# A change to a kernel

A Trainium2 kernel in raw Bass. Each change is traced through the code before it is run; then its result is given, and at the end why.

## The kernel

This version passes the check below. Parts that the changes do not touch are left out, as marked.

~~~python
import math
from contextlib import ExitStack
import numpy as np
import concourse.bass as bass
from concourse import mybir
F32 = mybir.dt.float32
F32R = mybir.dt.float32r
BF16 = mybir.dt.bfloat16
I32 = mybir.dt.int32
U8 = mybir.dt.uint8
ALU = mybir.AluOpType
ACT = mybir.ActivationFunctionType
AX = mybir.AxisListType
P = 128
D = 512
DC = D // P
HEADS = 16
HD = D // HEADS
# ... lines 19 to 21 left out
EXPERTS = 16
RANK = 32
TOK = 512
TJ = TOK // P
LN_EPS = 1e-5
GS_EPS = 1e-8
# ... lines 28 to 34 stand in the diff
SIN_MAX = 3.1415925
class Parts:
    pass
def after(eng, sem, n):
    if not isinstance(n, int) or n > 0:
        eng.wait_ge(sem, n)
def shape_constants():
    half = D // 2
    freqs = np.exp(np.arange(half, dtype=np.float32) * np.float32(-math.log(10000.0) / (half - 1)))
    out = np.zeros((P, C_COLS), np.float32)
# ... lines 45 to 51 stand in the diff
def rounds(eng, last, batch_of, first_full, last_full, emit):
    n = 0
    while n <= last:
        end = n
        while first_full <= n and end + 1 <= last_full and batch_of(end + 1) == batch_of(n):
            end += 1
        if end > n:
            with eng.Fori(n, end + 1) as i:
# ... lines 60 to 63 left out
class Chain:
    def __init__(self, eng, sem, base):
        self.eng, self.sem, self.base, self.n = eng, sem, base, 0
    def __call__(self, ins):
        self.n += 1
        ins.then_inc(self.sem, 1)
        self.eng.wait_ge(self.sem, self.base + self.n)
def setup_stage(nc, net, em):
    B = net.B
    with ExitStack() as ctx:
        def sb(name, shape, dt=F32):
            return ctx.enter_context(nc.sbuf_tensor(name, shape, dt))
        def sem(name):
            return ctx.enter_context(nc.semaphore(name))
        consts = net.consts
# ... lines 79 to 111 left out
        def _(sp):
            sp.dma_start(consts[:], net.given["shape_consts"]).then_inc(s_small, 16)
            sp.dma_start(ints[:, 0, :], rows(net.given["t_step"])).then_inc(s_small, 16)
            sp.dma_start(ints[:, 1, :], rows(net.given["domain"])).then_inc(s_small, 16)
# ... lines 116 to 124 left out
        def _(act):
# ... lines 126 to 130 left out
        def _(dve):
# ... lines 132 to 134 left out
            ident = consts[:, C_IDENT:C_IDENT + P]
# ... lines 136 to 180 left out
            for b in range(B):
# ... lines 182 to 188 left out
                for e in range(EXPERTS):
                    to = net.exp_w[:, b, :] if e == EXPERTS - 1 else wacc[:]
                    link(v.scalar_tensor_tensor(to, experts[:, e, :], hotv[:, b, e:e + 1], wacc[:], ALU.mult, ALU.add))
            for n in range(2 * B):
                b, k = divmod(n, 2)
                dve.wait_ge(s_ada, n + 1)
                to = net.ada_scale[:, b, :] if k == 0 else net.ada_shift[:, b, :]
# ... lines 196 to 201 left out
        def _(pe):
# ... lines 203 to 211 left out
def embed_weights(nc, ctx):
    def sb(name, shape, dt=F32):
        return ctx.enter_context(nc.sbuf_tensor(name, shape, dt))
# ... lines 215 to 225 left out
    em.bv = sb("em_bv", [P, D])
    em.x_in = sb("em_x_in", [P, TJ, D])
    em.gs = [sb(f"em_gs{i}", [P, 2, DC, RANK + 1]) for i in range(2)]
    em.s_x = ctx.enter_context(nc.semaphore("em_x_in_done"))
    em.s_w = ctx.enter_context(nc.semaphore("em_weights_in"))
    em.n_w = 14
    return em
def load_embed_weights(sp, net, em):
    xv = net.given["x"].rearrange("b (t j p) d -> (b t) p j d", j=TJ, p=P)
    sp.dma_start(em.x_in[:], xv[0]).then_inc(em.s_x, 16)
    sp.dma_start(em.down[:], net.given["down_WT"].rearrange("(c p) a -> p c a", p=P)).then_inc(em.s_w, 16)
    sp.dma_start(em.down_b[:], net.given["down_b"].rearrange("(p a) -> p a", a=1)).then_inc(em.s_w, 16)
    sp.dma_start(em.up[:], net.given["up_WT"]).then_inc(em.s_w, 16)
    for to, v in ((em.up_b, net.given["up_b"]), (em.gamma, net.given["ln_gamma"]), (em.beta, net.given["ln_beta"]), (em.bv, net.given["bv"])):
        sp.dma_start(to[:], rows(v)).then_inc(em.s_w, 16)
    for m, w in enumerate((net.given["U"], net.given["V"])):
        sp.dma_start(em.gs[0][:, m, :, 0:RANK], w.rearrange("(c p) r -> p c r", p=P)).then_inc(em.s_w, 16)
    for to, w in ((em.wq, net.given["Wq"]), (em.wk, net.given["Wk"]), (em.wv, net.given["Wv"])):
        sp.dma_start(to[:], w.rearrange("(c p) n -> p c n", p=P)).then_inc(em.s_w, 16)
    for k, v in enumerate((net.given["bq"], net.given["bk"])):
        sp.dma_start(em.bqk[:, k, :], v).then_inc(em.s_w, 16)
def embed_stage(nc, net, em):
    B, S = net.B, net.S
    NB = S // TOK
    NT = B * NB
    with ExitStack() as ctx:
        def sb(name, shape, dt=F32):
            return ctx.enter_context(nc.sbuf_tensor(name, shape, dt))
        def sem(name):
            return ctx.enter_context(nc.semaphore(name))
# ... lines 256 to 258 left out
        down_b, bqk, up_b, gamma, beta, bv = em.down_b, em.bqk, em.up_b, em.gamma, em.beta, em.bv
# ... lines 260 to 262 left out
        hid = sb("em_hid", [P, TOK])
        hid2 = sb("em_hid2", [P, TOK])
        res = sb("em_res", [P, TJ, D])
        x1_t = sb("em_x1_t", [P, DC, TOK])
# ... lines 267 to 273 stand in the diff
        rstd = sb("em_rstd", [P, TJ])
        gs_row = sb("em_gs_columns", [P, 2, DC, P])
        gs_norm = sb("em_gs_norms", [P, 4])
        half_of = sb("em_half", [P, 2])
# ... lines 278 to 286 left out
        ps_t = [ctx.enter_context(nc.psum_tensor(f"em_ps_t{i}", [P, 512], F32)) for i in range(4)]
        ps_m = [ctx.enter_context(nc.psum_tensor(f"em_ps_m{i}", [P, 512], F32)) for i in range(4)]
# ... lines 289 to 294 left out
        s_exp = sem("em_expert_done")
# ... lines 296 to 302 left out
        s_v_out = sem("em_v_ready")
# ... lines 304 to 312 left out
        s_qk_st = [sem(f"em_{a}_stored") for a in "qk"]
        s_v_st = sem("em_v_stored")
# ... lines 315 to 326 left out
        def drive(eng, emit):
            rounds(eng, NT, batch_of, 2, NT - 2, emit)
        block = ctx.enter_context(nc.Block())
        @block.sync
# ... lines 331 to 337 stand in the diff
                    sp.wait_ge(s_xup, n + 1)
                    sp.wait_ge(s_xt, 4 * n + 4)
                    sp.dma_start(x_in[:], xv[n + 1]).then_inc(s_x, 16)
                if n0 >= 1:
                    sp.wait_ge(s_x0, 8 * p + 8)
                    sp.dma_start(x1v[p], res[:]).then_inc(s_x1_st, 16)
                    for k, (hi, lo) in enumerate(((net.q_hi, net.q_lo), (net.k_hi, net.k_lo))):
                        sp.wait_ge(s_split, 8 * p + 4 * k + 4)
                        for to, frm in ((hi, qk_hi), (lo, qk_lo)):
# ... lines 347 to 353 stand in the diff
            sp.wait_ge(s_qk_st[1], 32 * NT)
            sp.wait_ge(s_v_st, 16 * NT)
        @block.tensor
        def _(pe):
            ident = net.consts[:, C_IDENT:C_IDENT + P]
            pe.wait_ge(s_w, 16 * n_w)
            def emit(n, n0, b):
# ... lines 361 to 371 left out
                if n0 >= 1:
                    for c in range(DC):
                        pe.wait_ge(s_x0, 8 * p + 8)
                        pe.wait_ge(s_xt_out, 4 * p + c + 1)
                        for j in range(TJ):
                            last = pe.transpose(ps_t[c][:, j * P:(j + 1) * P], res[:, j, c * P:(c + 1) * P], ident)
                        last.then_inc(s_x1t, 1)
                if n0 < NT:
# ... lines 380 to 386 left out
                    if n0 >= 2:
                        pe.wait_ge(s_v_out, 4 * (n - 2) + 4)
# ... lines 389 to 393 left out
                    pe.matmul(ps_m[1][:], net.exp_w[:, b, :], hid[:], start=True, stop=True).then_inc(s_exp, 1)
                    pe.wait_ge(s_hid2, n + 1)
                    for j in range(TJ):
                        pe.matmul(ps_m[j][:], hid2[:, j * P:(j + 1) * P], up[:], start=True, stop=True).then_inc(s_up, 1)
# ... lines 398 to 447 left out
        def _(act):
            act.wait_ge(s_w, 16 * n_w)
            def emit(n, n0, b):
# ... lines 451 to 467 left out
                if n0 >= 1:
                    for k in range(2):
                        for c in range(DC):
# ... lines 471 to 474 left out
                            act.activation(qk32[:, g % 2, :], ps_m[c][:], ACT.Identity,
                                           bias=bqk[:, k, c:c + 1]).then_inc(s_qk32, 1)
            drive(act, emit)
        @block.gpsimd
        def _(pool):
# ... lines 480 to 520 left out
        def _(dve):
# ... lines 522 to 529 left out
            def emit(n, n0, b):
                p = n - 1
                link = Chain(dve, s_link, n * 2 * (TJ + 1))
                def gs_turn(turn):
                    if n0 < 1:
                        return
                    for k in range(turn * per_turn, (turn + 1) * per_turn):
                        i = p * per_round + k
                        src, to = gs[k % 2], gs[(k + 1) % 2]
# ... lines 539 to 554 left out
                def splits(g0):
                    if n0 < 1:
                        return
                    for g in (g0, g0 + 1):
# ... lines 559 to 565 left out
                        v.scalar_tensor_tensor(qk_lo[:, k, c, :], frm, factor, qk_hi[:, k, c, :].bitcast(F32),
                                               ALU.mult, ALU.subtract).then_inc(s_split, 1)
# ... lines 568 to 577 left out
                def scaled(half):
                    factor = gamma[:] if half == 0 else net.ada_scale[:, b, :]
                    dve.wait_ge(s_rs, 2 * n + half + 1)
                    for j in range(TJ):
                        link(v.tensor_scalar(res[:, j, :], res[:, j, :], mv[:, j, 0:1], rstd[:, j:j + 1],
                                             ALU.subtract, ALU.mult))
                        v.tensor_tensor(res[:, j, :], res[:, j, :], factor, ALU.mult).then_inc(s_n1, 1)
                if n0 < NT:
                    dve.wait_ge(s_exp, n + 1)
                    if n0 >= 1:
                        dve.wait_ge(s_up, 4 * n)
                    v.tensor_scalar(hid2[:], ps_m[1][:], net.exp_bias[:, b:b + 1], None, ALU.add).then_inc(s_hid2, 1)
                    dve.wait_ge(s_xup, n + 1)
                    for j in range(TJ):
# ... lines 592 to 595 left out
                        v.tensor_tensor(res[:, j, :], ps_m[j][:], x_up[:, j, :], ALU.add).then_inc(s_res, 1)
# ... lines 597 to 610 left out
                splits(6)
                gs_turn(3)
                if n0 >= 1:
                    for j in range(TJ):
# ... lines 615 to 621 stand in the diff
                    (net.basis[:].rearrange("p c r -> p (c r)"), ps_t[0][:, 0:DC * RANK])]
            for n, (to, frm) in enumerate(ends):
                dve.wait_ge(s_end, n + 1)
                v.tensor_copy(to, frm).then_inc(s_end_out, 1)
# ... lines 626 to 979 stand in the diff
    NT = B * NB
    with ExitStack() as ctx:
        def sb(name, shape, dt=F32):
            return ctx.enter_context(nc.sbuf_tensor(name, shape, dt))
        def sem(name):
            return ctx.enter_context(nc.semaphore(name))
# ... lines 986 to 1011 left out
        ps_m = [ctx.enter_context(nc.psum_tensor(f"ff_ps_m{i}", [P, 512], F32)) for i in range(4)]
# ... lines 1013 to 1051 left out
        def _(sp):
            cxv = net.ctx.rearrange("(t j p) d -> t p j d", j=TJ, p=P)
# ... lines 1054 to 1064 left out
            def emit(n, n0, b):
                if n0 >= 2:
                    sp.wait_ge(s_f_out, n - 1)
                    sp.dma_start(fv[n - 2], feats[:]).then_inc(s_f_st, 16)
                if n0 < NT - 1:
                    sp.wait_ge(s_ct, 4 * n + 4)
                    sp.dma_start(cx[:], cxv[n + 1]).then_inc(s_cx, 16)
                    sp.wait_ge(s_res, 4 * n + 4)
                    sp.dma_start(x1[:], x1v[n + 1]).then_inc(s_x1, 16)
                if n0 >= 1 and n0 <= NT:
                    sp.wait_ge(s_x3, 4 * n)
                    sp.dma_start(x3v[n - 1], x3[:]).then_inc(s_x3_st, 16)
# ... lines 1077 to 1080 left out
        def _(pe):
            ident = net.consts[:, C_IDENT:C_IDENT + P]
# ... lines 1083 to 1167 left out
        def _(act):
# ... lines 1169 to 1213 left out
            def emit(n, n0, b):
                front, middle, tail = n0 < NT, 1 <= n0 <= NT, n0 >= 2
                if middle:
                    if n0 >= 2:
                        pool.wait_ge(s_x3, 4 * (n - 1))
                    pool.tensor_tensor(x2[:], res[:], b2[:].unsqueeze(1).broadcast_to([P, TJ, D]),
                                       ALU.add).then_inc(s_x2, 1)
                if front:
                    link = Chain(pool, s_plink, 3 + n)
                    pool.wait_ge(s_x1, 16 * (n + 1))
                    pool.tensor_tensor(x1[:], x1[:], bo[:].unsqueeze(1).broadcast_to([P, TJ, D]),
                                       ALU.add).then_inc(s_x1b, 1)
                    pool.wait_ge(s_mv, n + 1)
                    link(pool.tensor_tensor(rstd[:], mv[:, :, 1], eps[:], ALU.add))
                    pool.tensor_tensor(rstd[:], rstd[:], minus_half[:], ALU.pow).then_inc(s_rs, 1)
                    for j in range(TJ):
                        pool.wait_ge(s_n, 4 * n + j + 1)
                        pool.tensor_tensor(hn[:, j, :], hn[:, j, :], beta2[:], ALU.add).then_inc(s_hn, 1)
                if middle:
                    for j in range(TJ):
                        pool.wait_ge(s_x3, 4 * (n - 1) + j + 1)
                        pool.tensor_tensor(net.sums[:, b, :], net.sums[:, b, :], x3[:, j, :], ALU.add).then_inc(s_acc, 1)
                        pool.wait_ge(s_acc, 4 * (n - 1) + j + 1)
# ... lines 1237 to 1285 left out
def output_stage(nc, net):
    B, S = net.B, net.S
    NB = S // TOK
    GH = D // 4
# ... lines 1290 to 1292 left out
    with ExitStack() as ctx:
        def sb(name, shape, dt=F32):
            return ctx.enter_context(nc.sbuf_tensor(name, shape, dt))
        def sem(name):
            return ctx.enter_context(nc.semaphore(name))
# ... lines 1298 to 1318 left out
        s_pool = sem("ou_pooled_done")
# ... lines 1320 to 1332 left out
        def _(sp):
# ... lines 1334 to 1348 left out
            def store(m, more):
                for i in range(BUFS):
                    sp.wait_ge(s_y, (BUFS * m + i) * TJ + TJ + C_Y)
                    sp.dma_start(ov[BUFS * m + i], x3[i][:]).then_inc(s_out[i], 16)
                if more:
                    for i in range(BUFS):
                        sp.wait_ge(s_out[i], 16 * m + 16)
                        load(BUFS * (m + 1) + i, i)
# ... lines 1357 to 1364 left out
        def _(pe):
# ... lines 1366 to 1371 left out
            last.then_inc(s_pool, 1)
# ... lines 1373 to 1388 left out
        def _(act):
# ... lines 1390 to 1392 left out
            act.activation(act_in[:], ps_g[2][:, 0:B], ACT.Sigmoid, bias=gb2[:, 0:1]).then_inc(s_sig, 1)
        @block.vector
        def _(dve):
            v = nc.vector
            link = Chain(dve, s_dve, 0)
            v.nop().then_inc(s_y, C_Y)
# ... lines 1399 to 1402 left out
            link(v.tensor_tensor(resp[RANK:RANK + 1, :], resp[RANK:RANK + 1, :], extra[RANK:RANK + 1, :], ALU.add))
            dve.wait_ge(s_pool, 1)
            v.tensor_scalar(pooled[:].rearrange("p c b -> p (c b)"), ps_g[0][:, 0:DC * B], 1.0 / S, None,
                            ALU.mult).then_inc(s_pl, 1)
            dve.wait_ge(s_h1, 1)
            link(v.tensor_scalar(h1[:], ps_g[1][:, 0:B], gb1[:, 0:1], 0.0, ALU.add, ALU.max))
            v.tensor_scalar(h1[:], h1[:], gw2[:, 0:1], None, ALU.mult).then_inc(s_hr, 1)
            dve.wait_ge(s_sig, 2)
            link(v.tensor_tensor(strength[:], act_in[:], mod[:], ALU.mult))
            for b in range(B):
                last = v.tensor_scalar(resp_s[:, b, :], resp[:], strength[0:RANK + 1, b:b + 1], None, ALU.mult)
            last.then_inc(s_rs, 1)
            with dve.Fori(0, TURNS) as m:
                for i in range(BUFS):
                    dve.wait_ge(s_x3[i], 16 * m + 16)
                    for j in range(TJ):
                        dve.wait_ge(s_r, (BUFS * m + i) * TJ + j + 1)
                        v.tensor_tensor(x3[i][:, j, :], ps_r[j][:], x3[i][:, j, :], ALU.add).then_inc(s_y, 1)
def build_program(nc, t, out):
    B, S = t["x"].shape[0], t["x"].shape[1]
    def scratch(name, shape, dt=F32):
        return nc.dram_tensor(name, shape, dt, kind="Internal").ap()
    with ExitStack() as ctx:
        def sb(name, shape, dt=F32):
            return ctx.enter_context(nc.sbuf_tensor(name, shape, dt))
        net = Parts()
        net.B = B
        net.S = S
# ... lines 1431 to 1437 stand in the diff
        net.q_hi = scratch("q_hi", [D, B * S])
        net.q_lo = scratch("q_lo", [D, B * S])
        net.k_hi = scratch("k_hi", [D, B * S])
        net.k_lo = scratch("k_lo", [D, B * S])
        net.consts = sb("consts", [P, C_COLS])
        net.ident_bf = sb("ident_bf", [P, P], BF16)
        net.rot_c = sb("rot_c", [P, B, D])
        net.rot_s = sb("rot_s", [P, B, D])
        net.ada_scale = sb("ada_scale", [P, B, D])
        net.ada_shift = sb("ada_shift", [P, B, D])
        net.exp_w = sb("exp_w", [P, B, P])
        net.exp_bias = sb("exp_bias", [P, B])
        net.basis = sb("basis", [P, DC, RANK])
        net.sums = sb("sums", [P, B, D])
# ... lines 1452 to 1458 left out
def layout(inputs):
    a = {k: np.asarray(v) for k, v in inputs.items()}
    def flip(m):
        return np.ascontiguousarray(m.T)
# ... lines 1463 to 1496 left out
~~~

## The check

Each version is built for the chip and then run in the instruction-level simulator with its race detector on. The run must end, and the outputs must be finite and agree with the reference within bounds. A version can fail by a data race, a semaphore race, a deadlock, NaN or inf, wrong values, a read of memory that it has not written, or a refusal by the build. The simulator fills memory that was never written with NaN and refuses most reads of bytes that still belong to an earlier tile.

## Change 1, to the kernel above

~~~diff
--- before.py
+++ after.py
@@ -28,7 +28,7 @@
 MASKED = -1.0e38
 MAX_FLOOR = -3.0e37
 C_FREQ, C_IOTA, C_IDENT, C_STACK = 0, 2, 2 + EXPERTS, 2 + EXPERTS + P
-C_COLS = C_STACK + HD
+C_COLS = C_STACK + 2 * HD
 TWO_PI_HI, TWO_PI_MID = 6.28125, 0.0019350051879882812
 TWO_PI_LO = 2 * math.pi - TWO_PI_HI - TWO_PI_MID
 ROUND_MAGIC = 12582912.0
@@ -45,7 +45,7 @@
     out[:, C_FREQ:C_FREQ + 2] = freqs.astype(np.float32).reshape(2, P).T
     out[:, C_IOTA:C_IOTA + EXPERTS] = np.arange(EXPERTS, dtype=np.float32)
     out[:, C_IDENT:C_IDENT + P] = np.eye(P, dtype=np.float32)
-    out[:, C_STACK:C_STACK + HD] = np.tile(np.eye(HD, dtype=np.float32), (P // HD, 1))
+    out[:, C_STACK:C_STACK + 2 * HD] = np.tile(np.eye(2 * HD, dtype=np.float32), (2, 1))
     return out
 def rows(ap, n=P):
     return ap.rearrange("(a n) -> a n", a=1).broadcast_to([n, ap.shape[0]])
@@ -267,7 +267,7 @@
         qk32 = sb("em_qk32", [P, 2, TOK])
         qk_hi = sb("em_qk_hi", [P, 2, DC, TOK], F32R)
         qk_lo = sb("em_qk_lo", [P, 2, DC, TOK], F32R)
-        v_out = sb("em_v_out", [P, TJ, D])
+        v_out = sb("em_v_out", [P, HEADS, TJ, HD])
         stats = sb("em_stats", [P, TJ, 6])
         mv = sb("em_mv", [P, TJ, 2])
         wait_cell = sb("em_wait_cell", [P, 1])
@@ -331,7 +331,7 @@
         def _(sp):
             xv = net.given["x"].rearrange("b (t j p) d -> (b t) p j d", j=TJ, p=P)
             x1v = net.x1.rearrange("(t j p) d -> t p j d", j=TJ, p=P)
-            vv = net.v.rearrange("(t j p) d -> t p j d", j=TJ, p=P)
+            vv = net.v.rearrange("(t p) (h x) -> t p h x", p=P, h=HEADS)
             def emit(n, n0, b):
                 p = n - 1
                 if n0 < NT - 1:
@@ -347,7 +347,7 @@
                             tv = to.rearrange("(c p) (t n) -> t p c n", p=P, n=TOK)
                             sp.dma_start(tv[p], frm[:, k].bitcast(F32)).then_inc(s_qk_st[k], 16)
                     sp.wait_ge(s_v_out, 4 * p + 4)
-                    sp.dma_start(vv[p], v_out[:]).then_inc(s_v_st, 16)
+                    sp.dma_start(vv[p], v_out[:].rearrange("p h j d -> p h (j d)")).then_inc(s_v_st, 16)
             drive(sp, emit)
             sp.wait_ge(s_x1_st, 16 * NT)
             sp.wait_ge(s_qk_st[0], 32 * NT)
@@ -615,7 +615,8 @@
                         dve.wait_ge(s_v, 4 * p + j + 1)
                         if n0 >= 2 and j == 0:
                             dve.wait_ge(s_v_st, 16 * p)
-                        v.tensor_tensor(v_out[:, j, :], ps_m[j][:], bv[:], ALU.add).then_inc(s_v_out, 1)
+                        v.tensor_tensor(v_out[:, :, j, :], ps_m[j][:].rearrange("p (h d) -> p h d", d=HD),
+                                        bv[:].rearrange("p (h d) -> p h d", d=HD), ALU.add).then_inc(s_v_out, 1)
             drive(dve, emit)
             ends = [(vtv[:], ps_t[0][0:RANK, 0:RANK]), (u_t[:], ps_t[1][0:RANK, :]),
                     (u_top[:], ps_t[0][0:RANK, 0:RANK]), (mid[:], ps_t[1][0:RANK, 0:RANK]),
@@ -626,354 +627,279 @@
 def attention_stage(nc, net):
     B, S = net.B, net.S
     QB = S // P
-    KC = S // 512
-    HC = KC // 2
-    HALF = S // 2
-    GH = 4
-    G = HEADS // GH
     RING = 8
     PCOLS = S - 512
-    LOOPS = QB // 2
+    HALF = S // 2
+    SPAN = RING * P
+    QH = S // SPAN
+    NH = B * QH * HEADS
+    NU = NH * RING
+    KT = S // P
+    CH = S // 512
+    QUART = KT // 2
+    TB = 3
+    def place(u):
+        n, s = divmod(u, RING)
+        bq, h = divmod(n, HEADS)
+        b, qh = divmod(bq, QH)
+        return n, s, b, qh, h
     with ExitStack() as ctx:
         def sb(name, shape, dt=F32):
             return ctx.enter_context(nc.sbuf_tensor(name, shape, dt))
         def sem(name):
             return ctx.enter_context(nc.semaphore(name))
         tiles = sb("at_tiles", [P, RING, S])
-        k_st = [sb(f"at_k_stack{i}", [P, GH, S], F32R) for i in range(2)]
-        v_sb = [sb(f"at_v{i}", [P, QB, GH * HD]) for i in range(2)]
-        q_st = [sb(f"at_q_stack{i}", [P, GH, P], F32R) for i in range(2)]
+        k_st = [sb(f"at_k_stack{i}", [P, S], F32R) for i in range(2)]
+        q_st = [sb(f"at_q_stack{i}", [P, SPAN], F32R) for i in range(2)]
+        v_sb = [sb(f"at_v{i}", [P, KT, HD]) for i in range(2)]
         mask8 = [sb(f"at_mask8_{i}", [P, S], U8) for i in range(2)]
-        negm = [sb(f"at_negmask{i}", [P, S], BF16) for i in range(2)]
-        p_t = [sb(f"at_prob_t{i}", [P, S]) for i in range(2)]
-        cx_sb = [sb(f"at_ctx_parts{i}", [P, GH * P]) for i in range(2)]
-        cx_out = [sb(f"at_ctx_out{i}", [P, GH * HD]) for i in range(2)]
-        rmax = sb("at_rmax", [P, RING, 2])
-        nmax = sb("at_nmax", [P, RING])
-        wait_cell = sb("at_wait_cell", [P, RING, 2])
-        rsum = sb("at_rsum", [P, RING, 2])
-        rinv = sb("at_rinv", [P, 2, GH])
-        ps_s = ctx.enter_context(nc.psum_tensor("at_ps_s", [P, max(KC, 2) * 512], F32))
-        ps_p = [ctx.enter_context(nc.psum_tensor(f"at_ps_p{i}", [P, 512], F32)) for i in range(2)]
-        ps_c = [ctx.enter_context(nc.psum_tensor(f"at_ps_c{i}", [P, 512], F32)) for i in range(2)]
+        negm = sb("at_negmask", [P, RING, S], BF16)
+        p_t = [sb(f"at_prob_t{i}", [P, 2, KT, P]) for i in range(2)]
+        cx_sb = sb("at_ctx_parts", [P, P])
+        cx_all = sb("at_ctx_rows", [P, RING, D])
+        rmin = sb("at_rmin", [P, RING, 2])
+        rsum = sb("at_rsum", [P, RING])
+        rinv = sb("at_rinv", [P, 2])
+        ps_s = ctx.enter_context(nc.psum_tensor("at_ps_s", [P, S], F32))
+        ps_p = [ctx.enter_context(nc.psum_tensor(f"at_ps_p{i}", [P, 512], F32)) for i in range(TB)]
+        ps_c = ctx.enter_context(nc.psum_tensor("at_ps_c", [P, 512], F32))
         s_bias = [sem(f"at_bias_in{i}") for i in range(RING)]
         s_mask = [sem(f"at_mask_in{i}") for i in range(2)]
+        s_kin = [sem(f"at_k_in{i}") for i in range(2)]
         s_qin = [sem(f"at_q_in{i}") for i in range(2)]
-        s_kin = [sem(f"at_kv_in{i}") for i in range(2)]
+        s_vin = [sem(f"at_v_in{i}") for i in range(2)]
         s_nm = sem("at_negmask_ready")
         s_pool = sem("at_bias_masked")
         s_qk = sem("at_qk_done")
         s_sc = sem("at_scores_ready")
-        s_max = sem("at_max_ready")
         s_exp = sem("at_exp_ready")
-        s_pt = [sem(f"at_probs_transposed{i}") for i in range(2)]
-        s_pe = [sem(f"at_probs_t_ready{i}") for i in range(2)]
+        s_pt = [sem(f"at_probs_transposed{i}") for i in range(TB)]
+        s_pe = [sem(f"at_probs_t_ready{i}") for i in range(TB)]
         s_pv = sem("at_pv_done")
         s_cxs = sem("at_ctx_parts_ready")
         s_cxm = sem("at_ctx_summed")
         s_cxo = sem("at_ctx_ready")
-        s_dl = sem("at_dve_steps")
-        s_st = [sem(f"at_ctx_stored{i}") for i in range(2)]
-        C_NM, C_QK, C_SC, C_PE, C_PV, C_CXM, C_CXO = 2, 16, 2, 1, 2, 2, 2
-        C_PT1 = 4 * KC
-        C_ST = 16
-        def dve_takes(s, c):
-            return c % 2 == 1 and (s % 2 == 0 or c == 1)
-        def groups(eng, emit):
-            with eng.Fori(0, B) as b:
-                with eng.Fori(0, G // 2) as gp:
-                    for par in range(2):
-                        emit(b, gp * 2 + par, par, b * G + gp * 2 + par)
+        s_rv = sem("at_rinv_ready")
+        s_st = [sem(f"at_ctx_stored{i}") for i in range(RING // 2)]
+        def bank(u, c):
+            x = u * CH + c
+            return x % TB, x // TB
+        def dve_takes(u, c):
+            return c == 1 or (c == 3 and u % 2 == 1)
         block = ctx.enter_context(nc.Block())
         @block.sync
         def _(sp):
-            bias_v = net.given["bias"].rearrange("b h (t p) k -> (b h t) p k", p=P)
+            bias_v = net.given["bias"].rearrange("b h (t p) k -> b h t p k", p=P)
             mask_v = net.given["mask"].rearrange("b o (t p) k -> (b o t) p k", p=P)
-            kv = [a.rearrange("(g h d) (b s) -> b g d h s", h=GH, d=HD, s=S) for a in (net.k_hi, net.k_lo)]
-            qv = [a.rearrange("(g h d) (b t q) -> b g t d h q", h=GH, d=HD, b=B, q=P) for a in (net.q_hi, net.q_lo)]
-            vv = net.v.rearrange("(b t p) (g c) -> b g p t c", b=B, p=P, g=G)
-            def load_kv(par, b, g):
+            kv = [a.rearrange("(h d) (b s) -> h b d s", d=HD, s=S) for a in (net.k_hi, net.k_lo)]
+            qv = [a.rearrange("(h d) (b q s) -> h b q d s", d=HD, q=QH, s=SPAN) for a in (net.q_hi, net.q_lo)]
+            vv = net.v.rearrange("(b t p) (h x) -> b h p t x", b=B, p=P, h=HEADS)
+            def load_bias(u):
+                n, s, b, qh, h = place(u)
+                if u >= RING:
+                    for c in range(CH):
+                        k, i = bank(u - RING, c)
+                        if c >= CH - TB:
+                            sp.wait_ge(s_pt[k], i + 1)
+                sp.dma_start(tiles[:, s, :], bias_v[b, h, qh * RING + s]).then_inc(s_bias[s], 16)
+            def load_kq(n):
+                _, _, b, qh, h = place(n * RING)
+                i = n % 2
+                after(sp, s_qk, 2 * RING * (n - 1))
                 for part in range(4):
-                    sp.dma_start(k_st[par][part * HD:(part + 1) * HD].bitcast(F32), kv[part // 2][b, g]).then_inc(s_kin[par], 16)
-                sp.dma_start(v_sb[par][:], vv[b, g]).then_inc(s_kin[par], 16)
-            load_kv(0, 0, 0)
-            def emit(b, g, par, bg, lead=False):
-                def pair(it, heads=(GH, GH)):
-                    for q2 in range(2):
-                        w = bg * QB + it * 2 + q2
-                        qb = it * 2 + q2
-                        sp.wait_ge(s_qk, 8 * w + 8 - 16 + C_QK)
-                        for part in range(4):
-                            sp.dma_start(q_st[q2][part * HD:(part + 1) * HD].bitcast(F32),
-                                         qv[part % 2][b, g, qb]).then_inc(s_qin[q2], 16)
-                        sp.wait_ge(s_nm, w - 1 + C_NM)
-                        sp.dma_start(mask8[q2][:], mask_v[b * QB + qb]).then_inc(s_mask[q2], 16)
-                        for h in range(heads[q2]):
-                            u = w * GH + h
-                            r = q2 * GH + h
-                            sp.wait_ge(s_pt[1], (u - 7) * HC + C_PT1)
-                            sp.dma_start(tiles[:, r, :], bias_v[((0 if lead else bg) * GH + h) * QB + qb]).then_inc(s_bias[r], 16)
-                if lead:
-                    pair(0, (2, 0))
-                    return
-                pair(0)
-                sp.wait_ge(s_pv, bg * QB * GH + C_PV)
-                load_kv(1 - par, (b + (g + 1) // G) % B, (g + 1) % G)
-                with sp.Fori(1, LOOPS) as it:
-                    pair(it)
-            groups(sp, emit)
-            emit(0, 0, 0, B * G, lead=True)
-            sp.wait_ge(s_kin[0], 80 * (B * G // 2 + 1))
-            for q2 in range(2):
-                sp.wait_ge(s_qin[q2], 64 * (B * G * LOOPS + 1))
-                sp.wait_ge(s_mask[q2], 16 * (B * G * LOOPS + 1))
-                sp.wait_ge(s_bias[q2], 16 * (B * G * LOOPS + 1))
+                    rows_of = slice(part * HD, (part + 1) * HD)
+                    sp.dma_start(k_st[i][rows_of].bitcast(F32), kv[part // 2][h, b]).then_inc(s_kin[i], 16)
+                    sp.dma_start(q_st[i][rows_of].bitcast(F32), qv[part % 2][h, b, qh]).then_inc(s_qin[i], 16)
+            def load_v(n):
+                _, _, b, qh, h = place(n * RING)
+                after(sp, s_pv, 4 * (n - 1))
+                to = v_sb[n % 2][:].rearrange("p (t j) d -> p t (j d)", j=TJ)
+                sp.dma_start(to, vv[b, h]).then_inc(s_vin[n % 2], 16)
+            load_kq(0)
+            for u in range(RING):
+                load_bias(u)
+                if u < 2:
+                    sp.dma_start(mask8[u][:], mask_v[u]).then_inc(s_mask[u], 16)
+                else:
+                    sp.wait_ge(s_nm, u - 1)
+                    sp.dma_start(mask8[u % 2][:], mask_v[u]).then_inc(s_mask[u % 2], 16)
+            load_v(0)
+            for n in range(NH):
+                for s in range(RING):
+                    if n + 1 < NH:
+                        load_bias((n + 1) * RING + s)
+                        if s == 0:
+                            load_kq(n + 1)
+                        if s == 2:
+                            load_v(n + 1)
         @block.gpsimd
         def _(pool):
-            def masked(bg, it, s):
-                q2, h = divmod(s, GH)
-                w = bg * QB + it * 2 + q2
-                pool.wait_ge(s_bias[s], (bg * LOOPS + it) * 16 + 16)
+            for u in range(NU):
+                n, s, b, qh, h = place(u)
+                pool.wait_ge(s_bias[s], 16 * (n + 1))
                 if h == 0:
-                    pool.wait_ge(s_nm, w + 1 + C_NM)
-                pool.tensor_tensor(tiles[:, s, 0:PCOLS], tiles[:, s, 0:PCOLS], negm[q2][:, 0:PCOLS],
+                    pool.wait_ge(s_nm, (n // HEADS) * RING + s + 1)
+                pool.tensor_tensor(tiles[:, s, 0:PCOLS], tiles[:, s, 0:PCOLS], negm[:, s, 0:PCOLS],
                                    ALU.add).then_inc(s_pool, 1)
-            def emit(b, g, par, bg):
-                with pool.Fori(0, LOOPS) as it:
-                    for s in range(RING):
-                        masked(bg, it, s)
-            groups(pool, emit)
-            for s in range(2):
-                masked(B * G, 0, s)
         @block.tensor
         def _(pe):
             ident = net.consts[:, C_IDENT:C_IDENT + P]
-            stack = net.consts[:, C_STACK:C_STACK + HD]
-            pe.nop().then_inc(s_qk, C_QK)
-            pe.nop().then_inc(s_pt[1], C_PT1)
-            pe.nop().then_inc(s_pv, C_PV)
-            pe.nop().then_inc(s_cxm, C_CXM)
-            def emit(b, g, par, bg, lead=False):
-                def qk(it, s, side=par):
-                    q2, h = divmod(s, GH)
-                    w = bg * QB + it * 2 + q2
-                    u = w * GH + h
-                    if h == 0:
-                        pe.wait_ge(s_qin[q2], (bg * LOOPS + it) * 64 + 64)
-                    for a in range(2):
-                        pe.wait_ge(s_sc, 2 * (u - 1) + a + 1 + C_SC)
-                        for c in range(a * HC, (a + 1) * HC):
-                            out = ps_s[:, c * 512:(c + 1) * 512]
-                            masked = c == KC - 1
-                            last = pe.matmul(out, q_st[q2][:, h, :], k_st[side][:, h, c * 512:(c + 1) * 512],
-                                             start=True, stop=not masked)
-                            if masked:
-                                if h == 0:
-                                    pe.wait_ge(s_nm, w + 1 + C_NM)
-                                last = pe.matmul(out, net.ident_bf[:], negm[q2][:, PCOLS:S], start=False, stop=True)
-                        last.then_inc(s_qk, 1)
-                def transposes(it, s, chunks):
-                    q2, h = divmod(s, GH)
-                    u = (bg * QB + it * 2 + q2) * GH + h
-                    for c in chunks:
-                        pe.wait_ge(s_exp, 2 * u + c // HC + 1)
-                        pe.wait_ge(s_pe[c % 2], u * HC + c // 2 + C_PE)
-                        for y in range(4):
-                            last = pe.transpose(ps_p[c % 2][:, y * P:(y + 1) * P],
-                                                tiles[:, s, (4 * c + y) * P:(4 * c + y + 1) * P], ident)
-                        last.then_inc(s_pt[c % 2], 1)
-                def pv(it, s, chunks):
-                    q2, h = divmod(s, GH)
-                    w = bg * QB + it * 2 + q2
-                    u = w * GH + h
-                    for c in chunks:
-                        if h == 0 and c == 0:
-                            pe.wait_ge(s_cxo, w - 1 + C_CXO)
-                        pe.wait_ge(s_pe[c % 2], u * HC + c // 2 + 1 + C_PE)
-                        for y in range(4):
-                            t = 4 * c + y
-                            last = pe.matmul(ps_c[q2][y * HD:(y + 1) * HD, h * P:(h + 1) * P],
-                                             v_sb[par][:, t, h * HD:(h + 1) * HD], p_t[s % 2][:, t * P:(t + 1) * P],
-                                             start=(c == 0), stop=(c == KC - 1))
-                    if chunks[-1] == KC - 1:
-                        last.then_inc(s_pv, 1)
-                def parts_sum(it, q2):
-                    w = bg * QB + it * 2 + q2
-                    pe.wait_ge(s_cxs, w + 1)
-                    for h in range(GH):
-                        last = pe.matmul(ps_c[q2][:, h * HD:(h + 1) * HD], cx_sb[q2][:, h * P:(h + 1) * P], stack,
-                                         start=True, stop=True)
-                    last.then_inc(s_cxm, 1)
-                def slots(it, first, final):
-                    for s in range(RING):
-                        if final and s + 2 == RING:
-                            pe.wait_ge(s_kin[1 - par], (bg + par) * 40 + 80)
-                        qk(it + (s + 2) // RING, (s + 2) % RING, 1 - par if final and s + 2 >= RING else par)
-                        if s % GH == 1 and not (first and s < GH):
-                            if s < GH:
-                                parts_sum(it - 1, 1)
-                            else:
-                                parts_sum(it, 0)
-                        transposes(it, s, range(HC))
-                        if s > 0:
-                            pv(it, s - 1, range(HC, KC))
-                        elif not first:
-                            pv(it - 1, RING - 1, range(HC, KC))
-                        transposes(it, s, range(HC, KC))
-                        pv(it, s, range(HC))
-                    if final:
-                        pv(it, RING - 1, range(HC, KC))
-                        parts_sum(it, 1)
-                if lead:
-                    pe.wait_ge(s_kin[0], 80)
-                    qk(0, 0)
-                    qk(0, 1)
-                    return
-                slots(0, True, False)
-                if LOOPS > 2:
-                    with pe.Fori(1, LOOPS - 1) as it:
-                        slots(it, False, False)
-                slots(LOOPS - 1, False, True)
-            emit(0, 0, 0, 0, lead=True)
-            groups(pe, emit)
+            stack = net.consts[:, C_STACK:C_STACK + 2 * HD]
+            def qk(u):
+                n, s, b, qh, h = place(u)
+                if s == 0:
+                    pe.wait_ge(s_kin[n % 2], 64 * (n // 2 + 1))
+                    pe.wait_ge(s_qin[n % 2], 64 * (n // 2 + 1))
+                for a in range(2):
+                    after(pe, s_sc, 2 * (u - 1) + a + 1)
+                    for c in range(a * CH // 2, (a + 1) * CH // 2):
+                        out = ps_s[:, c * 512:(c + 1) * 512]
+                        masked = c == CH - 1
+                        last = pe.matmul(out, q_st[n % 2][:, s * P:(s + 1) * P], k_st[n % 2][:, c * 512:(c + 1) * 512],
+                                         start=True, stop=not masked)
+                        if masked:
+                            if h == 0:
+                                pe.wait_ge(s_nm, (n // HEADS) * RING + s + 1)
+                            last = pe.matmul(out, net.ident_bf[:], negm[:, s, PCOLS:S], start=False, stop=True)
+                    last.then_inc(s_qk, 1)
+            def transposes(u):
+                s = u % RING
+                pe.wait_ge(s_exp, u + 1)
+                for c in range(CH):
+                    k, i = bank(u, c)
+                    after(pe, s_pe[k], i)
+                    for y in range(4):
+                        t = 4 * c + y
+                        last = pe.transpose(ps_p[k][:, y * P:(y + 1) * P], tiles[:, s, t * P:(t + 1) * P], ident)
+                    last.then_inc(s_pt[k], 1)
+            def pv(pr, part):
+                n = pr * 2 // RING
+                if part == 0:
+                    after(pe, s_cxo, pr)
+                    if pr % 4 == 0:
+                        pe.wait_ge(s_vin[n % 2], 16 * (n // 2 + 1))
+                    for c in range(CH):
+                        k, i = bank(2 * pr + 1, c)
+                        pe.wait_ge(s_pe[k], i + 1)
+                for i in range(part * QUART // 2, (part + 1) * QUART // 2):
+                    for g in range(4):
+                        half, j = divmod(g, 2)
+                        t = half * QUART + i
+                        last = pe.matmul(ps_c[g * HD:(g + 1) * HD, 0:P], v_sb[n % 2][:, t, :], p_t[pr % 2][:, j, t, :],
+                                         start=(i == 0), stop=(i == QUART - 1))
+                if part == 1:
+                    last.then_inc(s_pv, 1)
+            def parts_sum(pr):
+                pe.wait_ge(s_cxs, pr + 1)
+                pe.matmul(ps_c[:, P:P + 2 * HD], cx_sb[:], stack, start=True, stop=True).then_inc(s_cxm, 1)
+            qk(0)
+            qk(1)
+            for u in range(NU + 4):
+                if u + 2 < NU:
+                    qk(u + 2)
+                if u % 2 == 0 and u >= 4:
+                    parts_sum((u - 4) // 2)
+                if u < NU:
+                    transposes(u)
+                if 2 <= u < NU + 2:
+                    pv((u - 2) // 2, u % 2)
         @block.scalar
         def _(act):
-            cxv = net.ctx.rearrange("(t p) (g c) -> t g p c", p=P, g=G)
-            def emit(b, g, par, bg, lead=False):
-                def exp(it, s, a):
-                    q2, h = divmod(s, GH)
-                    w = bg * QB + it * 2 + q2
-                    u = w * GH + h
-                    if a == 0:
-                        act.wait_ge(s_max, u + 1)
-                        if h == 0:
-                            act.wait_ge(s_cxo, w - 1 + C_CXO)
-                    half = tiles[:, s, a * HALF:(a + 1) * HALF]
-                    act.activation(half, half, ACT.Exp, bias=nmax[:, s:s + 1],
-                                   accum_out=rsum[:, s, a:a + 1]).then_inc(s_exp, 1)
-                def take(it, s, chunks):
-                    q2, h = divmod(s, GH)
-                    u = (bg * QB + it * 2 + q2) * GH + h
-                    for c in chunks:
-                        if dve_takes(s, c):
-                            continue
-                        act.wait_ge(s_pt[c % 2], u * HC + c // 2 + 1 + (C_PT1 if c % 2 else 0))
-                        act.wait_ge(s_pv, u - 1 + C_PV)
-                        act.activation(p_t[s % 2][:, c * 512:(c + 1) * 512], ps_p[c % 2][:],
-                                       ACT.Copy).then_inc(s_pe[c % 2], 1)
-                def parts(it, q2):
-                    w = bg * QB + it * 2 + q2
-                    act.wait_ge(s_pv, GH * w + GH + C_PV)
-                    act.wait_ge(s_cxm, w - 1 + C_CXM)
-                    act.activation(cx_sb[q2][:], ps_c[q2][:], ACT.Copy).then_inc(s_cxs, 1)
-                def store(it, q2):
-                    w = bg * QB + it * 2 + q2
-                    act.wait_ge(s_cxo, w + 1 + C_CXO)
-                    act.dma_start(cxv[b * QB + it * 2 + q2, g], cx_out[q2][:]).then_inc(s_st[q2], 16)
-                def slots(it, first, final):
-                    for s in range(RING):
-                        nxt = (it + (s + 1) // RING, (s + 1) % RING)
-                        exp(*nxt, 0)
-                        take(it, s, range(HC))
-                        if s % GH == 0 and not (first and s < GH):
-                            parts(*((it - 1, 1) if s < GH else (it, 0)))
-                        exp(*nxt, 1)
-                        take(it, s, range(HC, KC))
-                        if s % GH == 3 and not (first and s < GH):
-                            store(*((it - 1, 1) if s < GH else (it, 0)))
-                    if final:
-                        parts(it, 1)
-                        store(it, 1)
-                if lead:
-                    exp(0, 0, 0)
-                    exp(0, 0, 1)
-                    return
-                slots(0, True, False)
-                if LOOPS > 2:
-                    with act.Fori(1, LOOPS - 1) as it:
-                        slots(it, False, False)
-                slots(LOOPS - 1, False, True)
-            emit(0, 0, 0, 0, lead=True)
-            groups(act, emit)
-            for q2 in range(2):
-                act.wait_ge(s_st[q2], 16 * B * G * LOOPS + C_ST)
+            cxv = net.ctx.rearrange("(b q t p) c -> (b q) p t c", p=P, t=RING, q=QH)
+            mask_v = net.given["mask"].rearrange("b o (t p) k -> (b o t) p k", p=P)
+            def exp(u):
+                s = u % RING
+                act.wait_ge(s_sc, 2 * u + 2)
+                act.activation(tiles[:, s, :], tiles[:, s, :], ACT.Exp, bias=rmin[:, s, 1:2], scale=-1.0,
+                               accum_out=rsum[:, s:s + 1]).then_inc(s_exp, 1)
+            def take(u, c):
+                k, i = bank(u, c)
+                pr, j = divmod(u, 2)
+                after(act, s_pv, pr - 1)
+                act.wait_ge(s_pt[k], i + 1)
+                act.activation(p_t[pr % 2][:, j, 4 * c:4 * c + 4, :].rearrange("p t q -> p (t q)"), ps_p[k][:],
+                               ACT.Copy).then_inc(s_pe[k], 1)
+            def parts(pr):
+                act.wait_ge(s_pv, pr + 1)
+                act.activation(cx_sb[:], ps_c[:, 0:P], ACT.Copy).then_inc(s_cxs, 1)
+            exp(0)
+            for u in range(NU + 7):
+                n, s, b, qh, h = place(u)
+                if u % 2 == 0 and 4 <= u < NU + 4:
+                    parts((u - 4) // 2)
+                if u + 1 < NU:
+                    exp(u + 1)
+                if u < NU:
+                    for c in range(CH):
+                        if not dve_takes(u, c):
+                            take(u, c)
+                if u < NU - RING and h == HEADS - 1:
+                    w = (n // HEADS + 1) * RING + s
+                    act.wait_ge(s_nm, w - 1)
+                    act.dma_start(mask8[s % 2][:], mask_v[w]).then_inc(s_mask[s % 2], 16)
+                if u % 2 == 0 and u >= 6:
+                    pr = (u - 6) // 2
+                    if (pr // 4) % HEADS == HEADS - 1:
+                        act.wait_ge(s_cxo, pr + 1)
+                        of = slice(2 * (pr % 4), 2 * (pr % 4) + 2)
+                        act.dma_start(cxv[pr // (4 * HEADS)][:, of, :], cx_all[:, of, :]).then_inc(s_st[pr % 4], 16)
+            for i in range(RING // 2):
+                act.wait_ge(s_st[i], 16 * B * QH)
         @block.vector
         def _(dve):
             v = nc.vector
-            v.nop().then_inc(s_nm, C_NM)
-            v.nop().then_inc(s_sc, C_SC)
-            v.nop().then_inc(s_pe[0], C_PE)
-            v.nop().then_inc(s_pe[1], C_PE)
-            v.nop().then_inc(s_cxo, C_CXO)
-            v.nop().then_inc(s_st[0], C_ST)
-            v.nop().then_inc(s_st[1], C_ST)
-            def emit(b, g, par, bg, lead=False):
-                def convert(it, q2):
-                    dve.wait_ge(s_mask[q2], (bg * LOOPS + it) * 16 + 16)
-                    v.tensor_scalar(negm[q2][:], mask8[q2][:], MASKED, None, ALU.mult).then_inc(s_nm, 1)
-                def scores(it, s, a):
-                    q2, h = divmod(s, GH)
-                    u = (bg * QB + it * 2 + q2) * GH + h
-                    if a == 0:
-                        dve.wait_ge(s_pool, u + 1)
-                    else:
-                        dve.wait_ge(s_sc, 2 * u + 1 + C_SC)
-                    dve.wait_ge(s_qk, 2 * u + a + 1 + C_QK)
-                    half = tiles[:, s, a * HALF:(a + 1) * HALF]
-                    v.memset(wait_cell[:, s, a:a + 1], 0.0)
-                    v.tensor_tensor_reduce(out=half, in0=ps_s[:, a * HALF:(a + 1) * HALF], in1=half, scale=1.0,
-                                           scalar=MAX_FLOOR if a == 0 else rmax[:, s, 0:1], op0=ALU.add, op1=ALU.max,
-                                           accum_out=rmax[:, s, a:a + 1]).then_inc(s_sc, 1)
-                    if a == 1:
-                        dve.wait_ge(s_sc, 2 * u + 2 + C_SC)
-                        v.tensor_scalar(nmax[:, s:s + 1], rmax[:, s, 1:2], -1.0, None, ALU.mult).then_inc(s_max, 1)
-                def take(it, s, chunks):
-                    q2, h = divmod(s, GH)
-                    u = (bg * QB + it * 2 + q2) * GH + h
-                    for c in chunks:
-                        if not dve_takes(s, c):
-                            continue
-                        dve.wait_ge(s_pt[c % 2], u * HC + c // 2 + 1 + (C_PT1 if c % 2 else 0))
-                        dve.wait_ge(s_pv, u - 1 + C_PV)
-                        v.tensor_copy(p_t[s % 2][:, c * 512:(c + 1) * 512], ps_p[c % 2][:]).then_inc(s_pe[c % 2], 1)
-                def context(it, q2):
-                    w = bg * QB + it * 2 + q2
-                    link = Chain(dve, s_dl, w * 2)
-                    dve.wait_ge(s_cxm, w + 1 + C_CXM)
-                    sums = rsum[:, q2 * GH:(q2 + 1) * GH, :]
-                    link(v.tensor_tensor(rinv[:, q2, :], sums[:, :, 0], sums[:, :, 1], ALU.add))
-                    link(v.reciprocal(rinv[:, q2, :], rinv[:, q2, :]))
-                    dve.wait_ge(s_st[q2], (bg * LOOPS + it) * 16 + C_ST)
-                    v.tensor_tensor(cx_out[q2][:].rearrange("p (h d) -> p h d", h=GH),
-                                    ps_c[q2][:, 0:GH * HD].rearrange("p (h d) -> p h d", h=GH),
-                                    rinv[:, q2, :].unsqueeze(2).broadcast_to([P, GH, HD]), ALU.mult).then_inc(s_cxo, 1)
-                def slots(it, first, final):
-                    for s in range(RING):
-                        nxt = (it + (s + 2) // RING, (s + 2) % RING)
-                        scores(*nxt, 0)
-                        take(it, s, range(HC))
-                        scores(*nxt, 1)
-                        if nxt[1] % GH == 1:
-                            convert(nxt[0] + nxt[1] // GH, 1 - nxt[1] // GH)
-                        take(it, s, range(HC, KC))
-                        if s % GH == 2 and not (first and s < GH):
-                            context(*((it - 1, 1) if s < GH else (it, 0)))
-                    if final:
-                        context(it, 1)
-                if lead:
-                    convert(0, 0)
-                    for s in range(2):
-                        scores(0, s, 0)
-                        scores(0, s, 1)
-                    convert(0, 1)
-                    return
-                slots(0, True, False)
-                if LOOPS > 2:
-                    with dve.Fori(1, LOOPS - 1) as it:
-                        slots(it, False, False)
-                slots(LOOPS - 1, False, True)
-            emit(0, 0, 0, 0, lead=True)
-            groups(dve, emit)
+            def convert(w):
+                i = w % 2
+                dve.wait_ge(s_mask[i], 16 * (w // 2 + 1))
+                v.tensor_scalar(negm[:, w % RING, :], mask8[i][:], MASKED, None, ALU.mult).then_inc(s_nm, 1)
+            def scores(u, a):
+                s = u % RING
+                if a == 0:
+                    dve.wait_ge(s_pool, u + 1)
+                else:
+                    dve.wait_ge(s_sc, 2 * u + 1)
+                dve.wait_ge(s_qk, 2 * u + a + 1)
+                half = tiles[:, s, a * HALF:(a + 1) * HALF]
+                v.tensor_tensor_reduce(out=half, in0=ps_s[:, a * HALF:(a + 1) * HALF], in1=half, scale=-1.0,
+                                       scalar=-MAX_FLOOR if a == 0 else rmin[:, s, 0:1], op0=ALU.add, op1=ALU.min,
+                                       accum_out=rmin[:, s, a:a + 1]).then_inc(s_sc, 1)
+            def take(u, c):
+                k, i = bank(u, c)
+                pr, j = divmod(u, 2)
+                after(dve, s_pv, pr - 1)
+                dve.wait_ge(s_pt[k], i + 1)
+                v.tensor_copy(p_t[pr % 2][:, j, 4 * c:4 * c + 4, :].rearrange("p t q -> p (t q)"),
+                              ps_p[k][:]).then_inc(s_pe[k], 1)
+            def context(pr):
+                n, s, b, qh, h = place(2 * pr)
+                dve.wait_ge(s_cxm, pr + 1)
+                v.reciprocal(rinv[:], rsum[:, s:s + 2]).then_inc(s_rv, 1)
+                after(dve, s_st[s // 2], 16 * (n // HEADS))
+                dve.wait_ge(s_rv, pr + 1)
+                v.tensor_tensor(cx_all[:, s:s + 2, h * HD:(h + 1) * HD],
+                                ps_c[:, P:P + 2 * HD].rearrange("p (j d) -> p j d", j=2),
+                                rinv[:].unsqueeze(2).broadcast_to([P, 2, HD]), ALU.mult).then_inc(s_cxo, 1)
+            convert(0)
+            convert(1)
+            for u in range(2):
+                scores(u, 0)
+                scores(u, 1)
+            for w in range(2, RING):
+                convert(w)
+            for u in range(NU + 5):
+                n, s, b, qh, h = place(u)
+                if u + 2 < NU:
+                    scores(u + 2, 0)
+                if u < NU and dve_takes(u, 1):
+                    take(u, 1)
+                if u % 2 == 0 and 4 <= u < NU + 4:
+                    context((u - 4) // 2)
+                if u + 2 < NU:
+                    scores(u + 2, 1)
+                if u < NU and dve_takes(u, 3):
+                    take(u, 3)
+                if u < NU - RING and h == HEADS - 1:
+                    convert((n // HEADS + 1) * RING + s)
 def ffn_stage(nc, net):
     B, S = net.B, net.S
     NB = S // TOK
@@ -1431,7 +1357,7 @@
         net.out = out
         net.given = t
         net.x1 = scratch("x1", [B * S, D])
-        net.v = scratch("v", [B * S, D])
+        net.v = scratch("v", [B * S // TJ, TJ * D])
         net.ctx = scratch("ctx", [B * S, D])
         net.x3 = scratch("x3", [B * S, D])
         net.feats = scratch("feats", [RANK, B * S])
~~~

### Trace

1. Hunks, in order.
- `C_COLS` and the stack constant: `HD` columns become `2 * HD`, each an identity tiled twice.
- `v_out` becomes [P, HEADS, TJ, HD]. The `vv` store view, the store itself and the bias add follow it.
- The attention stage is rewritten and unrolled: new tiles, three `ps_p` banks, one `ps_c` bank, new semaphores and new bodies on five engines.
- `net.v` becomes [B*S/TJ, TJ*D].

2. Sizes. S is not printed. S=2048 fills PSUM under the old code (4+2+2 banks) and the new (4+3+1), so the trace uses it: CH=4, KT=16, QUART=8, QH=2. Attention SBUF in KiB: tiles 64, k 16, q 8, v 4, mask8 4, negm 32, p_t 32, cx_all 16, small parts below 1; about 177. The old set came to about 181 (64+64+16+4+4+8+16+4+1). The stage shrinks; consts grow by 128 bytes.

3. V layout. `v_out[:, :, j, :]` receives column h*32+d of `ps_m[j]`. The row in `net.v` is t*128+p and the column h*128+j*32+d, for token t*512+j*128+p. The load `"(b t p) (h x) -> b h p t x"` into `"p (t j) d -> p t (j d)"` puts it at `v_sb[p, 4t+j, d]`, key 128*(4t+j)+p. The layouts agree. `s_v_out` still rises by 4 per tile.

4. Does the half sum match the new stack? `half, j = divmod(g, 2)` puts partition 64*half+32*j+d in `ps_c`. The stack has a 1 where p%64 equals the column, so `parts_sum` gives column 32*j+d, summed over halves. `context` reads it as `"p (j d) -> p j d"` with `rinv` from `rsum[:, s:s+2]`, in the same j order.

5. `ps_c` holds two accumulations in one bank. The Trainium skill's PSUM page says a first-flag matmul clears written bits across the bank for its quadrants. Can `parts_sum` land inside an open pv group? `pv(pr,0)` runs at u=2pr+2, `pv(pr,1)` at 2pr+3, and `parts_sum(pr)` at 2pr+4, ahead of `pv(pr+1,0)`. At u=4: `parts_sum(0)`, transposes(4), `pv(1,0)`. No group is open then. The four interleaved groups sit in separate quadrants.

6. Bank access among engines. ACT reads columns 0:128 after `s_pv >= pr+1`; PE writes 128:192 after `s_cxs >= pr+1`; DVE reads after `s_cxm >= pr+1`; `pv(pr+1)` waits `after(pe, s_cxo, pr)` with its own index, so `context(pr)` is done. One chain orders everything on the bank. The single `cx_sb` and `rinv` are covered by it too: parts(pr) needs `s_pv >= pr+1`, and pv(pr) needed `s_cxo >= pr`.

7. Transposition banks: x=4u+c, bank x%3, use x//3. Unit 0 uses banks 0,1,2,0; unit 1 uses 1,2,0,1. Use i waits `after(pe, s_pe[k], i)`, and its copy waits `s_pt[k] >= i+1`, so increments from ACT and DVE on one semaphore cannot overtake each other. Each chunk has one taker: DVE c=1, plus c=3 for odd u; ACT the rest. `pv` part 0 waits for the four chunks of unit 2pr+1, whose last three touch all banks; earlier uses are implied. `p_t[pr%2]` is rewritten after `s_pv >= pr-1`, meaning pv(pr-2) is done.

8. Tile reload. `load_bias(u)` waits for chunks 1..3 of unit u-8; chunk 0 shares chunk 3's bank, so it is covered. Exp and scores of that unit precede its transposes through `s_exp`. `rsum` is not in that chain: exp(u+8) waits `s_sc`, and scores(u+8,1), u=2pr, is issued at DVE trip 2pr+6, after context(pr) at 2pr+4, whose `s_rv` wait proves the reciprocal finished.

9. K, Q and V. `load_kq(n)` waits `s_qk >= 16(n-1)`, all of n-2. `load_v(n)` waits `s_pv >= 4(n-1)`, the same point. PE waits 64*(n//2+1) for four DMAs on each of k and q, and 16*(n//2+1) for v. Each semaphore fills completely before its next set is issued.

10. Masks. First eight: DMA u waits `s_nm >= u-1`, so convert(u-2) has read that buffer. Mask 4 needs convert(2), behind scores(0) and scores(1); those need bias, k and q issued earlier on SP. Later, at u=120 (n=15, s=0), w=8: ACT waits `s_nm >= 7` and loads; DVE convert(8) follows. Can it overwrite `negm[:,0]` in use? scores(120) at trip 118 passed `s_pool >= 121` and `s_qk >= 242`, so both readers of that unit are done. Pool and PE wait `s_nm >= 9` before unit 128.

11. Arithmetic. `scale=-1.0` with `ALU.min` and start 3e37 stores -(score+bias), with `rmin` the negated row maximum; ACT forms exp(-x + rmin). This rests on the scale multiplying the op0 result before reduction, which the Trainium skill does not say. The two removed producers, `nmax` and the `wait_cell` memset, carried no `s_sc` wait; the wait on 2u+1 for `rmin[:, s, 0:1]` remains, and exp waits 2u+2, after both halves.

12. Cycle search at even u. PE: qk(u+2) needs scores(u+1,1) from DVE trip u-1; `parts_sum` needs ACT parts at trip u, needing pv from PE trip u-1; transposes need exp(u) from ACT trip u-1, and chunk 3 needs ACT take(u,0), after exp(u+1), after DVE trip u-1; pv needs context at DVE trip u, behind scores(u+2,0) and take(u,1), both already issued for by PE. No edge goes backwards. At odd u, DVE take(u,3) waits for chunk 3, which waits only for ACT take(u,0).

13. Tail. PE ends at u=NU+3: last `parts_sum` at NU+2 is pair NU/2-1, matched by `parts` and `context`. ACT's store at NU+4 is pair NU/2-1; at NU+6 pair NU/2 gives (pr//4)%16 = 0, so nothing is stored. `s_st[i]` receives B*QH stores, matching `16 * B * QH`. `cx_all` is rewritten only after `s_st[s // 2]` reaches 16*(n//HEADS).

14. Weighing. No fault appears. The riskiest new access is the shared `ps_c` bank, closed by `after(pe, s_cxo, pr)` and the placing of `parts_sum` between pairs. Doubt remains over the reduction's scale and the unprinted S. A pass is forecast.

Verdict before the run: it passes the check (chance of passing: 83 in 100).

### Result

The version passed the check. It also gave the right result on a Trainium2 chip.

## Why change 1 passed

A near version failed with a semaphore race:

~~~text
SemaphoreRace: DVE (I-38877) waits for semaphore $178 at_ctx_stored >= 32, which can be met by Activation (I-33077) (incremented it to 32) and also by Activation (I-33123) (incremented it to 64): on hardware the wait may pass after either.
~~~

From that version to this one:

~~~diff
--- before.py
+++ after.py
@@ -681,5 +681,5 @@
         s_cxo = sem("at_ctx_ready")
         s_rv = sem("at_rinv_ready")
-        s_st = sem("at_ctx_stored")
+        s_st = [sem(f"at_ctx_stored{i}") for i in range(RING // 2)]
         def bank(u, c):
             x = u * CH + c
@@ -843,6 +843,7 @@
                         act.wait_ge(s_cxo, pr + 1)
                         of = slice(2 * (pr % 4), 2 * (pr % 4) + 2)
-                        act.dma_start(cxv[pr // (4 * HEADS)][:, of, :], cx_all[:, of, :]).then_inc(s_st, 16)
-            act.wait_ge(s_st, 16 * 4 * B * QH)
+                        act.dma_start(cxv[pr // (4 * HEADS)][:, of, :], cx_all[:, of, :]).then_inc(s_st[pr % 4], 16)
+            for i in range(RING // 2):
+                act.wait_ge(s_st[i], 16 * B * QH)
         @block.vector
         def _(dve):
@@ -874,5 +875,5 @@
                 dve.wait_ge(s_cxm, pr + 1)
                 v.reciprocal(rinv[:], rsum[:, s:s + 2]).then_inc(s_rv, 1)
-                after(dve, s_st, 16 * (4 * (n // HEADS - 1) + s // 2 + 1))
+                after(dve, s_st[s // 2], 16 * (n // HEADS))
                 dve.wait_ge(s_rv, pr + 1)
                 v.tensor_tensor(cx_all[:, s:s + 2, h * HD:(h + 1) * HD],
~~~

The change could most easily have broken in the reuse of `cx_all`. Four stores per head block leave it, and DVE rewrites its slots in the next block while later stores of the old one may still be in flight.

In the near version all four stores raised one `s_st`. For the next block's second pair of slots its wait came to 16*(4*0+1+1) = 32. The message says that this can be met by I-33077, which incremented to 32, and also by I-33123, which incremented to 64. The count does not say which stores have landed.

The Trainium skill's DMA page supplies the rule: DMAs are not completed in issue order, a DMA's engines finish independently, and two DMAs in flight on one semaphore can fill each other's count, so each in-flight slot needs its own when a wait counts only some of the increments and the others are ordered neither after that wait nor after the counted ones.

Here `s_st[pr % 4]` belongs to one pair of slots, and `after(dve, s_st[s // 2], 16 * (n // HEADS))` waits for exactly that pair's stores. The next store on that semaphore waits `act.wait_ge(s_cxo, pr + 1)`, and the context step it needs has passed the DVE wait. One store per semaphore is therefore in flight at a time. The final wait of `16 * B * QH` counts B*QH stores on each.

The trace in hindsight. Step 13 decided it: it recounted B*QH stores per semaphore and quoted the wait on `s_st[s // 2]`. It did not say why one store per semaphore is in flight, and step 14 ranked `ps_c` as riskier.

Step 11 is false where it says the removed producers "carried no `s_sc` wait": the old `nmax` line stood behind `dve.wait_ge(s_sc, 2 * u + 2 + C_SC)`. The verdict is unharmed, since `exp` now waits `2 * u + 2` itself. Step 1's "each an identity tiled twice" holds for the new stack only: the old one tiled `np.eye(HD)` `P // HD` = 4 times.

Step 11's reading of `scale=-1.0` was a guess, and S=2048 in step 2 was assumed. The right result on the chip settles the first as far as this test goes; S stays unprinted.

To carry over. When a change lets several DMA stores of different slots be in flight together, check that every increment a wait does not count is ordered after that wait or after the increments it counts. A completion semaphore for each slot, whose next store is issued only after a wait that needs the previous one, gives this.
